# A change to a kernel

A Trainium2 kernel in raw Bass. Each change is traced through the code before it is run; then its result is given, and at the end why.

## The inputs

The reference program's inputs, by name, type and shape:

~~~text
x: float32 [12500, 128]
src: int32 [412500]
dst: int32 [412500]
edge_attr_64: float32 [412500, 64]
edge_weight: float32 [412500]
L0_gnn_W_msg_w: float32 [128, 192]
L0_gnn_W_msg_b: float32 [128]
L0_gnn_W_msg2_w: float32 [128, 128]
L0_gnn_W_msg2_b: float32 [128]
L0_gnn_W_apply_w: float32 [128, 256]
L0_gnn_W_apply_b: float32 [128]
L1_gnn_W_self: float32 [128, 128]
L1_gnn_b_self: float32 [128]
L1_gnn_W_nb: float32 [128, 128]
L1_gnn_b_nb: float32 [128]
L1_gnn_gamma: float32 [128]
L1_gnn_beta: float32 [128]
~~~

## The kernel

This version passes the check below.

~~~python
import concourse.bass as bass
from concourse import mybir
from contextlib import ExitStack
F32 = mybir.dt.float32
BF16 = mybir.dt.bfloat16
I32 = mybir.dt.int32
ALU = mybir.AluOpType
ACT = mybir.ActivationFunctionType
AX = mybir.AxisListType
ds = bass.ds
P = 128
N = 12500
E = 412500
DE = 64
G = 4
TILES_SB = 32
T = -(-E // (P * TILES_SB)) * TILES_SB
EP = T * P
NG = T // G
NBODY = NG // 8
NPOOL = T // TILES_SB
NTF, NREST = divmod(N, P)
NBATCH = -(-(N + P) // (P * G))
NT = NBATCH * G
NP = NT * P
LEN = EP // P
BIG = 3.4028234e38
LN_EPS = 1e-5
NORM_EPS = 1e-9
FILLS = -(-T // 512)
WS = ["wn", "wa1", "w2", "wa2", "wself", "wnb"]
BS = ["b_msg", "b2", "b_apply", "b_self", "b_nb", "gamma", "beta"]
def gnn(nc, x, edge_t, src_ring, dst_halo, dst_tiles, tile_base, weight_flat, mats, we, rows, out):
    p_table = nc.dram_tensor("p_table", (NP, P), F32, kind="Internal").ap()
    h_table = nc.dram_tensor("h_table", (NP, P), F32, kind="Internal").ap()
    ht_rows = nc.dram_tensor("ht_rows", (NBATCH * P, G * P), F32, kind="Internal").ap()
    self_rows = nc.dram_tensor("self_rows", (NP, P), F32, kind="Internal").ap()
    coef_flat = [nc.dram_tensor(n, (EP,), F32, kind="Internal").ap() for n in ("inv_flat", "alpha_flat")]
    with ExitStack() as ctx:
        def sb(name, shape, dt=F32):
            return ctx.enter_context(nc.sbuf_tensor(name, shape, dt))
        def sem(name):
            return ctx.enter_context(nc.semaphore(name))
        acc = sb("acc", [P, NP])
        xq = sb("xq", [P, NT, P])
        work = sb("work", [P, (10 * G + T // P + 1) * P])
        dloc = sb("dloc", [P, T])
        coef = sb("coef", [P, T])
        base = sb("base", [1, T], I32)
        rows_ring = sb("rows_ring", [P, 8 * G, P])
        idx = sb("idx", [P, 2, 4 * G], I32)
        onehot = sb("onehot", [P, 2, G * P])
        wmat = sb("wmat", [P, len(WS), P])
        we_sb = sb("we_sb", [P, P])
        brow = sb("brow", [P, len(BS), P])
        ident = sb("ident", [P, P])
        iota = sb("iota", [P, P])
        ones_b = sb("ones_b", [P, P], BF16)
        bias3 = sb("bias3", [P, 4, P], BF16)
        onec = sb("onec", [P, 1])
        zeroc = sb("zeroc", [P, 1])
        eps = sb("eps", [P, 1])
        stat6 = sb("stat6", [P, NT, 6])
        mean = sb("mean", [P, NT])
        var = sb("var", [P, NT])
        sc_a = sb("sc_a", [P, NT])
        sc_b = sb("sc_b", [P, NT])
        keep = sb("keep", [P, 4])
        rowk = sb("rowk", [1, 4 * P])
        w = {n: wmat[:, i, :] for i, n in enumerate(WS)}
        b = {n: brow[:, i, :] for i, n in enumerate(BS)}
        bias_at = {n: i for i, n in enumerate(("b_msg", "b2", "b_apply", "b_sn"))}
        def bias_rows(n):
            return bias3[:, bias_at[n]:bias_at[n] + 1, :].to_broadcast([P, G, P])
        def over4(n):
            return brow[:, BS.index(n):BS.index(n) + 1, :].to_broadcast([P, G, P])
        def four(ap):
            return ap.rearrange("p (t f) -> p t f", f=P)
        def flat(ap):
            return ap.rearrange("p t f -> p (t f)")
        def tiles(ap):
            return [ap[:, t * P:(t + 1) * P] for t in range(G)]
        def batch(c):
            return ds(c * (G * P), G * P)
        def q_rows(c):
            return xq[:, ds(c * G, G), :]
        def q_tile(c, t):
            return flat(xq[:, ds(c * G + t, 1), :])
        def u_tile(c, t):
            return acc[:, ds(c * (G * P) + t * P, P)]
        def of_tile(arr, c, t):
            return arr[:, ds(c * G + t, 1)]
        def scan_arrays(room):
            halo = room[:, 0:LEN + 2].bitcast(I32)
            eq = room[:, 3 * LEN + 2:3 * LEN + 2 + (LEN + 2) // 2].bitcast(BF16)[:, 0:LEN + 1]
            return halo, room[:, 0:LEN], room[:, LEN + 2:2 * LEN + 2], room[:, 2 * LEN + 2:3 * LEN + 2], eq
        cnt_arrays = scan_arrays(acc)
        soft_arrays = scan_arrays(flat(xq[:, :, :]))
        place = [work[:, 512 * n:512 * n + 512] for n in range(10)]
        stage = four(work[:, 10 * 512:])
        wgt = work[:, 10 * 512:10 * 512 + LEN]
        ef_ring, z_sb, m1t_sb, m2_sb = work[:, 0:2048], place[4:6], place[6:8], place[8:10]
        ring4 = [rows_ring[:, 4 * n:4 * n + 4, :] for n in range(6)]
        normed0, ht0, p_out = ring4[0:2], [flat(r) for r in ring4[2:4]], [flat(r) for r in ring4[4:6]]
        rest, split = flat(rows_ring[:, 24:28, :]), flat(rows_ring[:, 28:30, :]).bitcast(BF16)
        ht_in, sums_in, normed1, h2_out = place[0:2] + place[4:6], place[2:4], place[4:6], place[6:10]
        h2_in, h2t, self_out = place[8:10], place[0:2], place[4:6]
        squares, self_in, fin = place[6:8] + place[2:4], place[4:6] + place[8:10], place[0:2]
        banks = [ctx.enter_context(nc.psum_tensor(f"bank{i}", [P, G * P], F32)) for i in range(8)]
        ps_z, ps_m1t, ps_m2, ps_agg = banks[0:2], banks[2:4], banks[4:6], banks[6:8]
        ps_nb = banks[2:6]
        names = """weights_loaded counts_in_loaded soft_in_loaded tile_arrays_loaded pad_zeroed constants_made
            vector_order pool_order pool_turns vector_turns
            bias_ready var0_ready root0_ready normed0_ready normed0_turned ht0_ready p_in_psum p_ready
            ends_ready ends_turned ends_read carry_ready carry_turned carry_read
            less_max_ready exp_ready scalars_ready scalars_stored
            scalars_staged scalars_turned coef_filled sums_zeroed0 ring_zeroed dloc_ready x_reloaded
            counts_made z_in_psum z_ready m1t_in_psum m1t_ready m2_in_psum m2_ready onehot0_ready sums0_in_psum sums0_added
            x1_sums_copied x1_in_psum x1_added var1_ready root1_ready normed1_ready h2_ready sums_zeroed1
            h2_turned h2t_ready self_in_psum self_ready
            onehot1_ready sums1_in_psum sums1_added
            squares_ready norms_in_psum norm_root_ready nb_sums_copied nb_in_psum u_ready
            unit_arg_ready unit_root_ready var2_ready root2_ready centred_ready scaled_ready fin_ready""".split()
        S = {n: sem(n) for n in names}
        pair_names = "ht_stored p_stored h2_loaded self_stored out_stored edges_loaded idx0_loaded idx1_loaded"
        S2 = {n: [sem(f"{n}_{h}") for h in range(2)] for n in pair_names.split()}
        S2 |= {n: [sem(f"{n}_{h}") for h in range(4)] for n in ("ht_loaded", "h2_stored", "self_loaded")}
        s_x = [sem(f"x_loaded_{n}") for n in range(4)]
        s_rows = [[sem(f"rows{layer}_gathered_{k}") for k in range(8)] for layer in range(2)]
        s_idx = [S2["idx0_loaded"], S2["idx1_loaded"]]
        block = ctx.enter_context(nc.Block())
        def later(c, lag=1):
            return not isinstance(c, int) or c >= lag
        def each(eng, count, body):
            body(0)
            with eng.Fori(1, count) as c:
                body(c)
        def rounds(eng, body, slots, lag=0):
            for c in range(slots):
                body(c, c, 0)
            with eng.Fori(1, NBATCH // slots) as i:
                for h in range(slots):
                    body(slots * i + h, h, i)
            for c in range(NBATCH // slots * slots, NBATCH + lag):
                body(c, c % slots, c // slots)
        def pairs(eng, body, lag=0):
            rounds(eng, body, 2, lag)
        def used(slots, h):
            return (NBATCH - 1 - h) // slots + 1
        def has(c, lag=0):
            return not isinstance(c, int) or 0 <= c - lag < NBATCH
        def before(c, h, i):
            return c - 1, 1 - h, (i if h else i - 1)
        def bodies(eng, body, between=()):
            between = dict(between)
            body(0)
            at = 1
            for stop in [*sorted(between), NBODY]:
                if stop > at:
                    with eng.Fori(at, stop) as i:
                        body(i)
                at = stop
                if stop in between:
                    between[stop]()
            body(NBODY)
        def live(i, k, lag):
            return not isinstance(i, int) or 0 <= 8 * i + k - lag < NG
        class Order:
            def __init__(self, eng, s):
                self.eng, self.s, self.start, self.n = eng, s, 0, 0
            def link(self, ins):
                self.n += 1
                ins.then_inc(self.s, 1)
                self.eng.wait_ge(self.s, self.start + self.n)
            def rounds(self, body, slots):
                start = self.start + self.n
                def counted(c, h, i):
                    self.start, self.n = start + c, 0
                    body(c, h, i)
                    assert self.n == 1
                rounds(self.eng, counted, slots)
                self.start, self.n = start + NBATCH, 0
        STRIDE = 8
        at_step = [1 + STRIDE * (n + 1) for n in range(11)]
        parts = [0, 24, 48, 72, NTF]
        @block.sync
        def _(sp):
            def tiled(table, t0, t1):
                return table[t0 * P:t1 * P, :].rearrange("(t p) f -> p t f", p=P)
            def table_rows(table, c):
                return table[ds(c * (G * P), G * P), :].rearrange("(t p) f -> p t f", p=P)
            sp.dma_start(cnt_arrays[0], dst_halo).then_inc(S["counts_in_loaded"], 16)
            sp.dma_start(xq[:, 0:parts[1], :], tiled(x, 0, parts[1])).then_inc(s_x[0], 16)
            sp.dma_start(brow[:, :, :].rearrange("p k f -> p (k f)"), rows.partition_broadcast(P)).then_inc(S["weights_loaded"], 16)
            for n in range(1, 4):
                sp.dma_start(xq[:, parts[n]:parts[n + 1], :], tiled(x, parts[n], parts[n + 1])).then_inc(s_x[n], 16)
            sp.wait_ge(S["pad_zeroed"], 2)
            sp.dma_start(xq[0:NREST, NTF, :], x[NTF * P:N, :]).then_inc(s_x[3], 16)
            sp.dma_start(wmat[:, :, :], mats.rearrange("k p f -> p k f")).then_inc(S["weights_loaded"], 16)
            sp.dma_start(we_sb[0:DE, :], we).then_inc(S["weights_loaded"], 16)
            sp.dma_start(dloc[:, :].bitcast(I32), dst_tiles).then_inc(S["tile_arrays_loaded"], 16)
            sp.dma_start(coef[:, :].bitcast(I32), tile_base.partition_broadcast(P)).then_inc(S["tile_arrays_loaded"], 16)
            sp.dma_start(base[0:1, :], tile_base.rearrange("(a t) -> a t", a=1)).then_inc(S["tile_arrays_loaded"], 16)
            def store_p(c, h, i):
                if has(c):
                    sp.wait_ge(S["ht0_ready"], c + 1)
                    sp.dma_start(ht_rows[ds(c * P, P), :], ht0[h]).then_inc(S2["ht_stored"][h], 16)
                if has(c, 1):
                    c, h, i = before(c, h, i)
                    sp.wait_ge(S["p_ready"], c + 1)
                    sp.dma_start(table_rows(p_table, c), four(p_out[h])).then_inc(S2["p_stored"][h], 16)
            pairs(sp, store_p, lag=1)
            def store_scalars(n):
                sp.wait_ge(S["scalars_ready"], n + 1)
                tot = (cnt_arrays, soft_arrays)[n][3]
                sp.dma_start(coef_flat[n].rearrange("(p l) -> p l", p=P), tot).then_inc(S["scalars_stored"], 16)
            def stage_scalars(n):
                whole = T // P
                sp.wait_ge(S["scalars_stored"], 16 * n + 16)
                sp.dma_start(stage[:, 0:whole, :], coef_flat[n][0:whole * P * P].rearrange("(b t e) -> t b e", t=P, e=P)).then_inc(S["scalars_staged"], 16)
                sp.dma_start(stage[0:T - whole * P, whole, :], coef_flat[n][whole * P * P:EP].rearrange("(t e) -> t e", e=P)).then_inc(S["scalars_staged"], 16)
            def load_idx(layer, half, h, free):
                if free is not None:
                    sp.wait_ge(free, 4 * half - 4)
                sp.dma_start(idx[:, h, :], src_ring[ds(half, 1), :, :].rearrange("a p t -> (a p) t")).then_inc(s_idx[layer][h], 16)
            def loads0(i):
                for h in range(2):
                    half = 2 * i + h
                    if later(i):
                        load_idx(0, half, h, S["z_ready"])
                    for c in range(2):
                        chunk = 2 * half + c
                        if later(chunk, 2):
                            sp.wait_ge(S["z_in_psum"], 2 * chunk - 2)
                        sp.dma_start(ef_ring[0:DE, c * 1024:(c + 1) * 1024],
                                     edge_t[ds(chunk, 1), :, :].rearrange("a p t -> (a p) t")).then_inc(S2["edges_loaded"][c], 16)
            def load_soft():
                sp.wait_ge(S["coef_filled"], FILLS)
                sp.dma_start(soft_arrays[0], dst_halo).then_inc(S["soft_in_loaded"], 16)
                sp.dma_start(wgt, weight_flat.rearrange("(p l) -> p l", p=P)).then_inc(S["soft_in_loaded"], 16)
            def reload_x():
                sp.wait_ge(S["pad_zeroed"], 3)
                for n in range(4):
                    sp.dma_start(xq[:, parts[n]:parts[n + 1], :], tiled(x, parts[n], parts[n + 1])).then_inc(S["x_reloaded"], 16)
                sp.dma_start(xq[0:NREST, NTF, :], x[NTF * P:N, :]).then_inc(S["x_reloaded"], 16)
            for h in range(2):
                load_idx(0, h, h, None)
            store_scalars(0)
            stage_scalars(0)
            sp.wait_ge(S["ring_zeroed"], 1)
            loads0(0)
            at = 1
            for stop, what in ((2, load_soft), (at_step[-1] + 1, lambda: store_scalars(1)), (at_step[-1] + 5, reload_x), (NPOOL, None)):
                with sp.Fori(at, stop) as i:
                    loads0(i)
                at = stop
                if what:
                    what()
            def load_ht(c, h, i):
                if later(c, 4):
                    sp.wait_ge(S["x1_in_psum"], c - 3)
                elif h < 2:
                    sp.wait_ge(S["z_in_psum"], NG)
                else:
                    sp.wait_ge(S["m1t_in_psum"], NG)
                sp.dma_start(ht_in[h], ht_rows[ds(c * P, P), :]).then_inc(S2["ht_loaded"][h], 16)
            rounds(sp, load_ht, 4)
            sp.wait_ge(S["sums0_added"], T)
            stage_scalars(1)
            for h in range(2):
                load_idx(1, h, h, None)
            def store_h2(c, h, i):
                sp.wait_ge(S["h2_ready"], c + 1)
                sp.dma_start(table_rows(h_table, c), four(h2_out[h])).then_inc(S2["h2_stored"][h], 16)
            rounds(sp, store_h2, 4)
            for h in range(4):
                sp.wait_ge(S2["h2_stored"][h], 16 * used(4, h))
            def beside1(c, h, i):
                if has(c):
                    if later(c, 2):
                        sp.wait_ge(S["h2_turned"], c - 1)
                    sp.dma_start(four(h2_in[h]), table_rows(h_table, c)).then_inc(S2["h2_loaded"][h], 16)
                if has(c, 2):
                    sp.wait_ge(S["self_ready"], c - 1)
                    sp.dma_start(table_rows(self_rows, c - 2), four(self_out[h])).then_inc(S2["self_stored"][h], 16)
                if later(c):
                    for half in range(2):
                        load_idx(1, 2 * c + half, half, S["sums1_in_psum"])
            pairs(sp, beside1, lag=2)
            with sp.Fori(NBATCH + 2, NPOOL) as i:
                for h in range(2):
                    load_idx(1, 2 * i + h, h, S["sums1_in_psum"])
            for h in range(2):
                sp.wait_ge(S2["self_stored"][h], 16 * used(2, h))
            def load_self(c, h, i):
                if later(c, 4):
                    sp.wait_ge(S["u_ready"], c - 3)
                sp.dma_start(four(self_in[h]), table_rows(self_rows, c)).then_inc(S2["self_loaded"][h], 16)
            rounds(sp, load_self, 4)
            def store_out(c, h, i):
                sp.wait_ge(S["fin_ready"], c + 1)
                if isinstance(c, int) and (c + 1) * G > NTF:
                    for t in range(c * G, NTF):
                        sp.dma_start(out[t * P:(t + 1) * P, :], four(fin[h])[:, t - c * G, :]).then_inc(S2["out_stored"][h], 16)
                    sp.dma_start(out[NTF * P:N, :], four(fin[h])[0:NREST, NTF - c * G, :]).then_inc(S2["out_stored"][h], 16)
                else:
                    sp.dma_start(table_rows(out, c), four(fin[h])).then_inc(S2["out_stored"][h], 16)
            pairs(sp, store_out)
            extra = NTF - NTF // G * G
            for h in range(2):
                sp.wait_ge(S2["out_stored"][h], 16 * (used(2, h) + (extra if (NBATCH - 1) % 2 == h else 0)))
        @block.gpsimd
        def _(pool):
            pool.memset(xq[:, NTF:NT, :], 0.0).then_inc(S["pad_zeroed"], 1)
            pool.memset(we_sb[:, :], 0.0).then_inc(S["pad_zeroed"], 1)
            pool.memset(ident[:, :], 0.0).then_inc(S["pool_order"], 1)
            pool.iota(iota[:, :], [[1, P]], base=0, channel_multiplier=0,
                      allow_small_or_imprecise_dtypes=True).then_inc(S["constants_made"], 1)
            pool.memset(ones_b[:, :], 1.0).then_inc(S["constants_made"], 1)
            pool.memset(onec[:, :], 1.0).then_inc(S["constants_made"], 1)
            pool.memset(eps[:, :], LN_EPS).then_inc(S["constants_made"], 1)
            pool.memset(zeroc[:, :], 0.0).then_inc(S["constants_made"], 1)
            pool.wait_ge(S["pool_order"], 1)
            pool.affine_select(out=ident[:, :], in_=ident[:, :], compare_op=ALU.not_equal, fill=1.0,
                               base=0, pattern=[[-1, P]], channel_multiplier=1).then_inc(S["constants_made"], 1)
            pool.memset(ef_ring, 0.0).then_inc(S["ring_zeroed"], 1)
            def gather(layer, table, i):
                for h in range(2):
                    pool.wait_ge(s_idx[layer][h], 16 * i + 16)
                    pool.sem_inc(S["pool_turns"], 1)
                    for k in range(4):
                        for j in range(G):
                            pool.indirect_dma_start(
                                out=rows_ring[:, 16 * h + G * k + j, :], out_offset=None, in_=table[:, :],
                                in_offset=bass.IndirectOffsetOnAxis(ap=idx[:, h, G * k + j:G * k + j + 1], axis=0),
                            ).then_inc(s_rows[layer][4 * h + k], 16)
            pool.wait_ge(S["bias_ready"], 1)
            for h in range(2):
                pool.wait_ge(S2["p_stored"][h], 16 * used(2, h))
                pool.wait_ge(S2["ht_stored"][h], 16 * used(2, h))
            each(pool, NPOOL, lambda i: gather(0, p_table, i))
            with pool.Fori(0, NBATCH) as c:
                pool.wait_ge(S["x1_sums_copied"], c + 1)
                pool.sem_inc(S["pool_turns"], 1)
                pool.tensor_copy(acc[:, batch(c)], zeroc[:, :].to_broadcast([P, G * P])).then_inc(S["sums_zeroed1"], 1)
            for h in range(4):
                pool.wait_ge(S2["h2_stored"][h], 16 * used(4, h))
            each(pool, NPOOL, lambda i: gather(1, h_table, i))
            with pool.Fori(0, NBATCH) as c:
                pool.wait_ge(S["centred_ready"], c + 1)
                pool.sem_inc(S["pool_turns"], 1)
                u4 = four(acc[:, batch(c)])
                pool.tensor_tensor(u4, u4, over4("gamma"), ALU.mult).then_inc(S["scaled_ready"], 1)
        @block.scalar
        def _(act):
            act.wait_ge(S["constants_made"], 6)
            act.wait_ge(S["var0_ready"], 1)
            act.activation(sc_a[:, :], var[:, :], ACT.Sqrt, bias=eps[:, :]).then_inc(S["root0_ready"], 1)
            def table_p(c, h, i):
                if has(c):
                    act.wait_ge(S["normed0_turned"], c + 1)
                    if later(c, 2):
                        act.wait_ge(S["p_in_psum"], c - 1)
                        act.wait_ge(S2["ht_stored"][h], 16 * i)
                    act.activation(ht0[h], ps_z[h][:, :], ACT.Relu).then_inc(S["ht0_ready"], 1)
                if has(c, 1):
                    c, h, i = before(c, h, i)
                    act.wait_ge(S["p_in_psum"], c + 1)
                    if later(c, 2):
                        act.wait_ge(S2["p_stored"][h], 16 * i)
                    act.activation(p_out[h], ps_m1t[h][:, :], ACT.Copy).then_inc(S["p_ready"], 1)
            pairs(act, table_p, lag=1)
            def fill(n):
                for q in range(FILLS):
                    act.wait_ge(S["scalars_turned"], n * FILLS + q + 1)
                    width = min(512, T - 512 * q)
                    act.activation(coef[:, 512 * q:512 * q + width], ps_m1t[q % 2][:, 0:width], ACT.Copy).then_inc(S["coef_filled"], 1)
            act.wait_ge(S["counts_made"], 1)
            at0, at1 = 2 * LEN + 2, 3 * LEN + 2
            for a, b_ in ((0, at0), (at1, NP)):
                act.activation(acc[:, a:b_], zeroc[:, :].to_broadcast([P, b_ - a]), ACT.Copy).then_inc(S["sums_zeroed0"], 1)
            act.wait_ge(S["dloc_ready"], 1)
            act.wait_ge(S["scalars_stored"], 16)
            act.activation(acc[:, at0:at1], zeroc[:, :].to_broadcast([P, at1 - at0]), ACT.Copy).then_inc(S["sums_zeroed0"], 1)
            fill(0)
            def layer0(i):
                for k in range(8):
                    if live(i, k, 1):
                        g, slot = 8 * i + k - 1, (k + 1) % 2
                        act.wait_ge(S["m1t_in_psum"], g + 1)
                        if later(g, 2):
                            act.wait_ge(S["m2_in_psum"], g - 1)
                        act.activation(m1t_sb[slot], ps_m1t[slot][:, :], ACT.Relu).then_inc(S["m1t_ready"], 1)
                    if live(i, k, 2):
                        g, slot = 8 * i + k - 2, k % 2
                        act.wait_ge(S["m2_in_psum"], g + 1)
                        if later(g, 2):
                            act.wait_ge(S["sums0_in_psum"], g - 1)
                        act.activation(m2_sb[slot], ps_m2[slot][:, :], ACT.Relu).then_inc(S["m2_ready"], 1)
            def exponentials():
                act.wait_ge(S["less_max_ready"], 1)
                act.activation(wgt, wgt, ACT.Exp).then_inc(S["exp_ready"], 1)
            bodies(act, layer0, {at_step[4]: exponentials})
            def copy_sums(copied, read):
                def body(c, h, i):
                    if later(c, 2):
                        act.wait_ge(read, c - 1)
                    act.activation(sums_in[h], acc[:, batch(c)], ACT.Copy).then_inc(copied, 1)
                pairs(act, body)
            act.wait_ge(S["z_in_psum"], NG)
            act.wait_ge(S["sums0_added"], T)
            copy_sums(S["x1_sums_copied"], S["x1_in_psum"])
            fill(1)
            act.wait_ge(S["var1_ready"], 1)
            act.activation(sc_a[:, :], var[:, :], ACT.Sqrt, bias=eps[:, :]).then_inc(S["root1_ready"], 1)
            def table_h2(c, h, i):
                act.wait_ge(S["normed1_ready"], c + 1)
                if later(c, 4):
                    act.wait_ge(S2["h2_stored"][h], 16 * i)
                act.activation(h2_out[h], normed1[h % 2], ACT.Relu).then_inc(S["h2_ready"], 1)
            rounds(act, table_h2, 4)
            def self_part(c, h, i):
                act.wait_ge(S["h2_turned"], c + 1)
                if later(c, 2):
                    act.wait_ge(S["self_in_psum"], c - 1)
                act.activation(h2t[h], ps_m1t[h][:, :], ACT.Copy).then_inc(S["h2t_ready"], 1)
                act.wait_ge(S["self_in_psum"], c + 1)
                if later(c, 2):
                    act.wait_ge(S2["self_stored"][h], 16 * i)
                act.activation(self_out[h], ps_m2[h][:, :], ACT.Copy).then_inc(S["self_ready"], 1)
            pairs(act, self_part)
            act.wait_ge(S["sums1_added"], T)
            def norms(c, h, i):
                if later(c, 4):
                    act.wait_ge(S["norms_in_psum"], c - 3)
                act.activation(squares[h], acc[:, batch(c)], ACT.Square).then_inc(S["squares_ready"], 1)
            rounds(act, norms, 4)
            act.wait_ge(S["norms_in_psum"], NBATCH)
            act.activation(sc_a[:, :], ps_z[0][:, 0:NT], ACT.Sqrt).then_inc(S["norm_root_ready"], 1)
            copy_sums(S["nb_sums_copied"], S["nb_in_psum"])
            act.wait_ge(S["unit_arg_ready"], 1)
            act.activation(sc_b[:, :], sc_b[:, :], ACT.Sqrt).then_inc(S["unit_root_ready"], 1)
            act.wait_ge(S["var2_ready"], 1)
            act.activation(sc_a[:, :], sc_a[:, :], ACT.Sqrt, bias=eps[:, :]).then_inc(S["root2_ready"], 1)
        @block.vector
        def _(dve):
            order = Order(dve, S["vector_order"])
            link = order.link
            def row_stats(src, c):
                dve.sem_inc(S["vector_turns"], 1)
                for t in range(G):
                    ins = dve.bn_stats(flat(stat6[:, ds(c * G + t, 1), :]), src(c, t))
                return ins
            def mean_and_var():
                me, se, mo, so = (stat6[:, :, n] for n in (1, 2, 4, 5))
                link(dve.tensor_tensor(mean[:, :], me, mo, ALU.subtract))
                link(dve.tensor_tensor(mean[:, :], mean[:, :], mean[:, :], ALU.mult))
                link(dve.scalar_tensor_tensor(var[:, :], mean[:, :], P / 4.0, se, ALU.mult, ALU.add))
                link(dve.tensor_tensor(var[:, :], var[:, :], so, ALU.add))
                link(dve.tensor_scalar(var[:, :], var[:, :], 1.0 / P, None, ALU.mult))
                link(dve.tensor_tensor(mean[:, :], me, mo, ALU.add))
                link(dve.tensor_scalar(mean[:, :], mean[:, :], 0.5, None, ALU.mult))
            def normalise(dst, src, c, scale):
                for t in range(G):
                    ins = dve.tensor_scalar(dst(t), src(c, t), of_tile(mean, c, t), of_tile(scale, c, t), ALU.subtract, ALU.mult)
                return ins
            link(dve.memset(rowk[:, :], 0.0))
            dve.wait_ge(S["constants_made"], 6)
            carries = [0]
            def scan(dst, mask, data, op0, op1, initial, back):
                way = slice(None, None, -1) if back else slice(None)
                link(dve.tensor_tensor_scan(dst[:, way], mask[:, way], data[:, way], initial, op0, op1))
            def carried_scan(dst, mask, data, op0, op1, initial, back):
                scan(dst, mask, data, op0, op1, initial, back)
                carries[0] += 1
                n = carries[0]
                end = dst[:, 0:1] if back else dst[:, LEN - 1:LEN]
                link(dve.tensor_copy(keep[:, 2:3], end))
                dve.sem_inc(S["ends_ready"], 1)
                dve.wait_ge(S["ends_turned"], n)
                link(dve.tensor_copy(rowk[0:1, 0:2 * P], ps_z[0][0:1, 0:2 * P]))
                dve.sem_inc(S["ends_read"], 1)
                ends, flags = rowk[0:1, 0:P], rowk[0:1, P:2 * P]
                if op0 == ALU.min:
                    link(dve.tensor_scalar(flags, flags, 2.0, -1.0, ALU.mult, ALU.add))
                    link(dve.tensor_scalar(flags, flags, BIG, None, ALU.mult))
                if back:
                    link(dve.tensor_tensor_scan(rowk[0:1, 3 * P:4 * P - 1][:, ::-1], flags[:, 1:P][:, ::-1], ends[:, 1:P][:, ::-1], initial, op0, op1))
                else:
                    link(dve.tensor_tensor_scan(rowk[0:1, 2 * P + 1:3 * P], flags[:, 0:P - 1], ends[:, 0:P - 1], initial, op0, op1))
                dve.sem_inc(S["carry_ready"], 1)
                dve.wait_ge(S["carry_turned"], n)
                link(dve.tensor_copy(keep[:, 3:4], ps_z[1][:, 0:1]))
                dve.sem_inc(S["carry_read"], 1)
                scan(dst, mask, data, op0, op1, keep[:, 3:4], back)
            def equalities(arrays):
                halo, _, _, _, eq = arrays
                link(dve.tensor_tensor(eq, halo[:, 1:LEN + 2], halo[:, 0:LEN + 1], ALU.is_equal))
            def forward(arrays, mask, data, op0, op1, initial):
                carried_scan(arrays[2], mask, data, op0, op1, initial, False)
            def back_over(arrays):
                _, _, fwd, tot, eq = arrays
                same_after = eq[:, 1:LEN + 1]
                link(dve.scalar_tensor_tensor(fwd, same_after, 0.0, fwd, ALU.is_equal, ALU.mult))
                carried_scan(tot, same_after, fwd, ALU.mult, ALU.add, 0.0, True)
            link(dve.memset(keep[:, :], 0.0))
            dve.wait_ge(S["counts_in_loaded"], 16)
            equalities(cnt_arrays)
            cnt_eq = cnt_arrays[4]
            link(dve.tensor_reduce(keep[:, 0:1], cnt_eq[:, 0:LEN], AX.X, ALU.min))
            link(dve.tensor_reduce(keep[:, 1:2], cnt_eq[:, 1:LEN + 1], AX.X, ALU.min))
            forward(cnt_arrays, cnt_eq[:, 0:LEN], onec[:, :].to_broadcast([P, LEN]), ALU.mult, ALU.add, 0.0)
            back_over(cnt_arrays)
            dve.sem_inc(S["counts_made"], 1)
            for n in range(4):
                dve.wait_ge(s_x[n], 16 if n < 3 else 32)
                with dve.Fori(parts[n] // (3 * G), parts[n + 1] // (3 * G)) as c:
                    for third in range(3):
                        row_stats(q_tile, 3 * c + third)
            row_stats(q_tile, NBATCH - 1)
            link(dve.memset(keep[:, 2:3], 0.0))
            mean_and_var()
            dve.sem_inc(S["var0_ready"], 1)
            dve.wait_ge(S["weights_loaded"], 48)
            link(dve.tensor_tensor(b["b_self"], b["b_self"], b["b_nb"], ALU.add))
            biases, bias_parts = flat(brow[:, 0:4, :]), flat(bias3[:, :, :])
            link(dve.tensor_copy(split, biases))
            link(dve.tensor_scalar(bias_parts, split, ident[:, 0:1], None, ALU.mult))
            link(dve.tensor_tensor(rest, biases, split, ALU.subtract))
            for part in (1, 2):
                link(dve.tensor_copy(split, rest))
                link(dve.scalar_tensor_tensor(bias_parts, split, ident[:, part:part + 1], bias_parts, ALU.mult, ALU.add))
                if part == 1:
                    link(dve.tensor_tensor(rest, rest, split, ALU.subtract))
            dve.sem_inc(S["bias_ready"], 1)
            dve.wait_ge(S["root0_ready"], 1)
            link(dve.reciprocal(sc_a[:, :], sc_a[:, :]))
            def norm0(c, h, i):
                if later(c, 2):
                    dve.wait_ge(S["normed0_turned"], c - 1)
                normalise(lambda t: normed0[h][:, t, :], q_tile, c, sc_a).then_inc(S["normed0_ready"], 1)
            pairs(dve, norm0)
            dve.reciprocal(cnt_arrays[3], cnt_arrays[3]).then_inc(S["scalars_ready"], 1)
            dve.wait_ge(S["tile_arrays_loaded"], 48)
            dve.tensor_tensor(dloc[:, :], dloc[:, :].bitcast(I32), coef[:, :].bitcast(I32), ALU.subtract).then_inc(S["dloc_ready"], 1)
            _, lim, fwd, tot, eq = soft_arrays
            same_before = eq[:, 0:LEN]
            def limits():
                dve.wait_ge(S["soft_in_loaded"], 32)
                equalities(soft_arrays)
                link(dve.tensor_scalar(lim, same_before, 2.0, -1.0, ALU.mult, ALU.add))
                link(dve.tensor_scalar(lim, lim, BIG, None, ALU.mult))
            def less_max():
                dve.tensor_tensor(wgt, wgt, tot, ALU.subtract).then_inc(S["less_max_ready"], 1)
            def forward_sums():
                dve.wait_ge(S["exp_ready"], 1)
                forward(soft_arrays, same_before, wgt, ALU.mult, ALU.add, 0.0)
            def invert(n):
                part = tot[:, n * LEN // 4:(n + 1) * LEN // 4]
                link(dve.reciprocal(part, part))
                if n == 3:
                    dve.tensor_tensor(tot, tot, wgt, ALU.mult).then_inc(S["scalars_ready"], 1)
            def clear_last_tiles():
                dve.wait_ge(S["scalars_stored"], 32)
                dve.memset(xq[:, NTF:NT, :], 0.0).then_inc(S["pad_zeroed"], 1)
            steps = [limits,
                     lambda: forward(soft_arrays, lim, wgt, ALU.min, ALU.max, -BIG),
                     lambda: back_over(soft_arrays),
                     less_max,
                     lambda: None,
                     forward_sums,
                     lambda: back_over(soft_arrays),
                     lambda: invert(0), lambda: invert(1), lambda: invert(2), lambda: invert(3)]
            def bases(group):
                _, at = nc.values_load_multi_w_load_instructions(
                    base[0:1, ds(G * group, G)], engines=[mybir.EngineType.DVE], min_val=0, max_val=N,
                    skip_runtime_bounds_check_because="destinations are nodes or N")
                return at
            def sums_and_onehots(i, k, lag_sum, lag_hot, in_psum, added, hot):
                adds, hots = live(i, k, lag_sum), live(i, k, lag_hot)
                gs, gh = 8 * i + k - lag_sum, 8 * i + k - lag_hot
                if adds:
                    at = bases(gs)
                    dve.wait_ge(in_psum, gs + 1)
                for j in range(G):
                    if adds:
                        if later(gs * G + j):
                            dve.wait_ge(added, gs * G + j)
                        win = acc[:, ds(at[j], P)]
                        dve.tensor_tensor(win, win, ps_agg[k % 2][:, j * P:(j + 1) * P], ALU.add).then_inc(added, 1)
                    if hots:
                        t = gh * G + j
                        ins = dve.tensor_scalar(onehot[:, k % 2, j * P:(j + 1) * P], iota[:, :], dloc[:, ds(t, 1)], coef[:, ds(t, 1)],
                                                ALU.is_equal, ALU.mult)
                if hots:
                    ins.then_inc(hot, 1)
            def layer0(i):
                for k in range(8):
                    g, slot = 8 * i + k, k % 2
                    if live(i, k, 0):
                        dve.wait_ge(S["z_in_psum"], g + 1)
                        dve.wait_ge(s_rows[0][k], 64 * i + 64)
                        if later(g, 2):
                            dve.wait_ge(S["m1t_in_psum"], g - 1)
                        dve.tensor_tensor(four(z_sb[slot]), four(ps_z[slot][:, :]),
                                          rows_ring[:, G * k:G * k + G, :], ALU.add).then_inc(S["z_ready"], 1)
                    sums_and_onehots(i, k, 4, 2, S["sums0_in_psum"], S["sums0_added"], S["onehot0_ready"])
            dve.wait_ge(S["coef_filled"], FILLS)
            dve.wait_ge(S["sums_zeroed0"], 3)
            bodies(dve, layer0, [*zip(at_step, steps), (at_step[-1] + 3, clear_last_tiles)])
            dve.wait_ge(S["x_reloaded"], 80)
            def x1(c, h, i):
                dve.wait_ge(S["x1_in_psum"], c + 1)
                ins = dve.tensor_tensor(q_rows(c), q_rows(c), four(ps_z[h][:, :]), ALU.add)
                link(ins)
                dve.sem_inc(S["x1_added"], 1)
                row_stats(q_tile, c)
            order.rounds(x1, 2)
            link(dve.memset(keep[:, 2:3], 0.0))
            mean_and_var()
            dve.sem_inc(S["var1_ready"], 1)
            dve.wait_ge(S["root1_ready"], 1)
            link(dve.reciprocal(sc_a[:, :], sc_a[:, :]))
            def norm1(c, h, i):
                if later(c, 2):
                    dve.wait_ge(S["h2_ready"], c - 1)
                normalise(lambda t: four(normed1[h])[:, t, :], q_tile, c, sc_a).then_inc(S["normed1_ready"], 1)
            pairs(dve, norm1)
            def layer1(i):
                for k in range(8):
                    sums_and_onehots(i, k, 2, 0, S["sums1_in_psum"], S["sums1_added"], S["onehot1_ready"])
            dve.wait_ge(S["coef_filled"], 2 * FILLS)
            dve.wait_ge(S["sums_zeroed1"], NBATCH)
            dve.sem_inc(S["vector_turns"], 1)
            def beside1(i):
                layer1(i)
                dve.tensor_tensor(q_rows(i), q_rows(i), over4("beta"), ALU.add)
            each(dve, NBATCH, beside1)
            with dve.Fori(NBATCH, NBODY) as i:
                layer1(i)
            layer1(NBODY)
            dve.wait_ge(S["norm_root_ready"], 1)
            link(dve.tensor_scalar(sc_a[:, :], sc_a[:, :], NORM_EPS, None, ALU.add))
            link(dve.reciprocal(sc_a[:, :], sc_a[:, :]))
            def u_rows(c, h, i):
                if has(c):
                    dve.wait_ge(S["nb_in_psum"], c + 1)
                    dve.wait_ge(S2["self_loaded"][h], 16 * i + 16)
                for t in range(G) if has(c) else ():
                    ins = dve.scalar_tensor_tensor(u_tile(c, t), ps_nb[h][:, t * P:(t + 1) * P], of_tile(sc_a, c, t),
                                                   four(self_in[h])[:, t, :], ALU.mult, ALU.add)
                if has(c):
                    ins.then_inc(S["u_ready"], 1)
                if has(c, 1):
                    dve.wait_ge(S["u_ready"], c)
                    row_stats(u_tile, c - 1)
            rounds(dve, u_rows, 4, lag=1)
            link(dve.memset(keep[:, 2:3], 0.0))
            mean_and_var()
            link(dve.tensor_tensor(sc_b[:, :], mean[:, :], mean[:, :], ALU.mult))
            link(dve.tensor_tensor(sc_b[:, :], sc_b[:, :], var[:, :], ALU.add))
            dve.tensor_scalar(sc_b[:, :], sc_b[:, :], P / 4.0, None, ALU.mult).then_inc(S["unit_arg_ready"], 1)
            dve.wait_ge(S["unit_root_ready"], 1)
            link(dve.tensor_scalar(sc_b[:, :], sc_b[:, :], NORM_EPS, None, ALU.add))
            link(dve.reciprocal(sc_b[:, :], sc_b[:, :]))
            link(dve.tensor_scalar(sc_b[:, :], sc_b[:, :], 0.5, None, ALU.mult))
            link(dve.tensor_tensor(sc_a[:, :], sc_b[:, :], sc_b[:, :], ALU.mult))
            dve.tensor_tensor(sc_a[:, :], sc_a[:, :], var[:, :], ALU.mult).then_inc(S["var2_ready"], 1)
            dve.wait_ge(S["root2_ready"], 1)
            link(dve.reciprocal(sc_a[:, :], sc_a[:, :]))
            link(dve.tensor_tensor(sc_a[:, :], sc_a[:, :], sc_b[:, :], ALU.mult))
            def last(c, h, i):
                if has(c):
                    normalise(lambda t: u_tile(c, t), u_tile, c, sc_a).then_inc(S["centred_ready"], 1)
                if has(c, 2):
                    dve.wait_ge(S["scaled_ready"], c - 1)
                    if later(c, 4):
                        dve.wait_ge(S2["out_stored"][h], 16 * (i - 1))
                    dve.tensor_tensor(four(fin[h]), four(acc[:, batch(c - 2)]), q_rows(c - 2), ALU.add).then_inc(S["fin_ready"], 1)
            last(0, 0, 0)
            last(1, 1, 0)
            last(2, 0, 1)
            last(3, 1, 1)
            with dve.Fori(2, NBATCH // 2) as i:
                for h in range(2):
                    last(2 * i + h, h, i)
            for c in range(NBATCH // 2 * 2, NBATCH + 2):
                last(c, c % 2, c // 2)
        @block.tensor
        def _(pe):
            def turn(dst, src):
                for d, s in zip(tiles(dst), src):
                    ins = pe.transpose(d, s, ident[:, :])
                return ins
            def products(dst, pairs_of, bias=None):
                if bias is not None:
                    pe.matmul(four(dst), ones_b[:, :], bias_rows(bias), start=True, stop=False)
                for t in range(G):
                    for n, (left, right) in enumerate(pairs_of):
                        ins = pe.matmul(tiles(dst)[t], left[t], right[t] if isinstance(right, list) else right,
                                        start=bias is None and n == 0,
                                        stop=n == len(pairs_of) - 1 and (bias is None or t == G - 1))
                return ins
            def carry(n, back, groups):
                if groups:
                    pe.wait_ge(S["z_ready"], groups)
                pe.wait_ge(S["ends_ready"], n)
                pe.matmul(ps_z[0][0:1, 0:P], keep[:, 2:3], ident[:, :], start=True, stop=True)
                pe.matmul(ps_z[0][0:1, P:2 * P], keep[:, back:back + 1], ident[:, :], start=True, stop=True).then_inc(S["ends_turned"], 1)
                pe.wait_ge(S["carry_ready"], n)
                at = (3 if back else 2) * P
                pe.matmul(ps_z[1][:, 0:1], rowk[0:1, at:at + P], onec[0:1, 0:1], start=True, stop=True).then_inc(S["carry_turned"], 1)
                pe.wait_ge(S["ends_read"], n)
                pe.wait_ge(S["carry_read"], n)
            pe.wait_ge(S["constants_made"], 6)
            carry(1, 0, 0)
            carry(2, 1, 0)
            pe.wait_ge(S["weights_loaded"], 48)
            pe.wait_ge(S["bias_ready"], 1)
            def table_p(c, h, i):
                if has(c):
                    pe.wait_ge(S["normed0_ready"], c + 1)
                    if later(c, 2):
                        pe.wait_ge(S["ht0_ready"], c - 1)
                    turn(ps_z[h][:, :], [normed0[h][:, t, :] for t in range(G)]).then_inc(S["normed0_turned"], 1)
                if has(c, 1):
                    c, h, i = before(c, h, i)
                    pe.wait_ge(S["ht0_ready"], c + 1)
                    if later(c, 2):
                        pe.wait_ge(S["p_ready"], c - 1)
                    products(ps_m1t[h][:, :], [(tiles(ht0[h]), w["wn"])], "b_msg").then_inc(S["p_in_psum"], 1)
            pairs(pe, table_p, lag=1)
            def fill(n):
                pe.wait_ge(S["scalars_staged"], 32 * n + 32)
                for q in range(FILLS):
                    if n * FILLS + q > 1:
                        pe.wait_ge(S["coef_filled"], n * FILLS + q - 1)
                    for j in range(4 * q, min(4 * q + 4, T // P + 1)):
                        h = min(P, T - j * P)
                        ins = pe.transpose(ps_m1t[q % 2][:, (j % 4) * P:(j % 4) * P + h], stage[0:h, j, :], ident[0:h, 0:h])
                    ins.then_inc(S["scalars_turned"], 1)
            fill(0)
            pe.wait_ge(S["coef_filled"], FILLS)
            def layer0(i):
                for k in range(8):
                    if live(i, k, 0):
                        g, slot, c = 8 * i + k, k % 2, k // 2 % 2
                        pe.wait_ge(S2["edges_loaded"][c], 32 * i + 16 * (k // 4) + 16)
                        if later(g, 2):
                            pe.wait_ge(S["z_ready"], g - 1)
                        at = c * 1024 + slot * 512
                        products(ps_z[slot][:, :], [(tiles(ef_ring[:, at:at + 512]), we_sb[:, :])]).then_inc(S["z_in_psum"], 1)
                    if live(i, k, 1):
                        g, slot = 8 * i + k - 1, (k + 1) % 2
                        pe.wait_ge(S["z_ready"], g + 1)
                        if later(g, 2):
                            pe.wait_ge(S["m1t_ready"], g - 1)
                        turn(ps_m1t[slot][:, :], tiles(z_sb[slot])).then_inc(S["m1t_in_psum"], 1)
                    if live(i, k, 2):
                        g, slot = 8 * i + k - 2, k % 2
                        pe.wait_ge(S["m1t_ready"], g + 1)
                        if later(g, 2):
                            pe.wait_ge(S["m2_ready"], g - 1)
                        products(ps_m2[slot][:, :], [(tiles(m1t_sb[slot]), w["w2"])], "b2").then_inc(S["m2_in_psum"], 1)
                    if live(i, k, 3):
                        g, slot = 8 * i + k - 3, (k + 1) % 2
                        pe.wait_ge(S["m2_ready"], g + 1)
                        pe.wait_ge(S["onehot0_ready"], g + 1)
                        if later(g, 2):
                            pe.wait_ge(S["sums0_added"], 4 * g - 4)
                        products(ps_agg[slot][:, :], [(tiles(m2_sb[slot]), tiles(onehot[:, slot, :]))]).then_inc(S["sums0_in_psum"], 1)
            between = {}
            for n, (step, back) in enumerate(((1, 0), (2, 1), (5, 0), (6, 1))):
                between[at_step[step]] = lambda n=n, back=back, step=step: carry(3 + n, back, 8 * at_step[step])
            bodies(pe, layer0, between)
            def x1(c, h, i):
                pe.wait_ge(S2["ht_loaded"][h], 16 * i + 16)
                pe.wait_ge(S["x1_sums_copied"], c + 1)
                if later(c, 2):
                    pe.wait_ge(S["x1_added"], c - 1)
                products(ps_z[h % 2][:, :], [(tiles(ht_in[h]), w["wa1"]), (tiles(sums_in[h % 2]), w["wa2"])], "b_apply").then_inc(S["x1_in_psum"], 1)
            rounds(pe, x1, 4)
            fill(1)
            pe.wait_ge(S["coef_filled"], 2 * FILLS)
            def layer1(i):
                for k in range(8):
                    if live(i, k, 0):
                        g, slot = 8 * i + k, k % 2
                        pe.wait_ge(s_rows[1][k], 64 * i + 64)
                        pe.wait_ge(S["onehot1_ready"], g + 1)
                        if later(g, 2):
                            pe.wait_ge(S["sums1_added"], 4 * g - 4)
                        products(ps_agg[slot][:, :], [([rows_ring[:, G * k + j, :] for j in range(G)], tiles(onehot[:, slot, :]))]).then_inc(S["sums1_in_psum"], 1)
            def beside1(c, h, i):
                pe.wait_ge(S2["h2_loaded"][h], 16 * i + 16)
                if later(c, 2):
                    pe.wait_ge(S["h2t_ready"], c - 1)
                turn(ps_m1t[h][:, :], tiles(h2_in[h])).then_inc(S["h2_turned"], 1)
                layer1(c)
                pe.wait_ge(S["h2t_ready"], c + 1)
                if later(c, 2):
                    pe.wait_ge(S["self_ready"], c - 1)
                products(ps_m2[h][:, :], [(tiles(h2t[h]), w["wself"])], "b_sn").then_inc(S["self_in_psum"], 1)
            pairs(pe, beside1)
            with pe.Fori(NBATCH, NBODY) as i:
                layer1(i)
            def norms(c, h, i):
                pe.wait_ge(S["squares_ready"], c + 1)
                for t in range(G):
                    ins = pe.matmul(ps_z[0][:, ds(c * G + t, 1)], squares[h][:, t * P:(t + 1) * P], onec[:, :], start=True, stop=True)
                ins.then_inc(S["norms_in_psum"], 1)
            rounds(pe, norms, 4)
            def neighbours(c, h, i):
                pe.wait_ge(S["nb_sums_copied"], c + 1)
                if later(c, 4):
                    pe.wait_ge(S["u_ready"], c - 3)
                products(ps_nb[h][:, :], [(tiles(sums_in[h % 2]), w["wnb"])]).then_inc(S["nb_in_psum"], 1)
            rounds(pe, neighbours, 4)
_ARGS = ["x", "edge_t", "src_ring", "dst_halo", "dst_tiles", "tile_base", "weight_flat", "mats", "we", "rows"]
def kernel(x, src, dst, edge_attr_64, edge_weight, L0_gnn_W_msg_w, L0_gnn_W_msg_b, L0_gnn_W_msg2_w, L0_gnn_W_msg2_b,
           L0_gnn_W_apply_w, L0_gnn_W_apply_b, L1_gnn_W_self, L1_gnn_b_self, L1_gnn_W_nb, L1_gnn_b_nb, L1_gnn_gamma,
           L1_gnn_beta):
    import numpy as np
    import concourse.bacc as bacc
    from concourse.bass_utils import run_bass_kernel_spmd as run
    c = np.ascontiguousarray
    pad = EP - E
    dst_pad = np.pad(np.asarray(dst), (0, pad), constant_values=N)
    src_pad = np.pad(np.asarray(src), (0, pad))
    ends = np.pad(dst_pad, 1, constant_values=-1)
    edges = np.pad(np.asarray(edge_attr_64), ((0, pad), (0, 0)))
    wm, wa = np.asarray(L0_gnn_W_msg_w), np.asarray(L0_gnn_W_apply_w)
    arrays = {
        "x": c(x),
        "edge_t": c(edges.reshape(EP // 1024, 1024, DE).transpose(0, 2, 1)),
        "src_ring": c(src_pad.reshape(T // 16, 16, P).transpose(0, 2, 1)),
        "dst_halo": np.stack([ends[p * LEN:p * LEN + LEN + 2] for p in range(P)]),
        "dst_tiles": c(dst_pad.reshape(T, P).T),
        "tile_base": c(dst_pad.reshape(T, P)[:, 0]),
        "weight_flat": np.pad(np.asarray(edge_weight), (0, pad)),
        "mats": np.stack([wm[:, :P].T, wa[:, :P].T, np.asarray(L0_gnn_W_msg2_w).T, wa[:, P:].T,
                          np.asarray(L1_gnn_W_self), np.asarray(L1_gnn_W_nb)]),
        "we": c(wm[:, P:].T),
        "rows": np.concatenate([np.asarray(v) for v in (L0_gnn_W_msg_b, L0_gnn_W_msg2_b, L0_gnn_W_apply_b, L1_gnn_b_self,
                                                        L1_gnn_b_nb, L1_gnn_gamma, L1_gnn_beta)]),
    }
    nc = bacc.Bacc("TRN2", target_bir_lowering=False, num_devices=1)
    ins = [nc.dram_tensor(f"in_{n}", arrays[n].shape, mybir.dt.from_np(arrays[n].dtype), kind="ExternalInput").ap() for n in _ARGS]
    out = nc.dram_tensor("rows_out", (N, P), F32, kind="ExternalOutput").ap()
    gnn(nc, *ins, out)
    r = run(nc, [{f"in_{n}": arrays[n] for n in _ARGS}], core_ids=[0])
    return r.results[0]["rows_out"]
~~~

## The check

Each version is built for the chip and then run in the instruction-level simulator with its race detector on. The run must end, and the outputs must be finite and agree with the reference within bounds. A version can fail by a data race, a semaphore race, a deadlock, NaN or inf, wrong values, a read of memory that it has not written, or a refusal by the build. The simulator fills memory that was never written with NaN and refuses most reads of bytes that still belong to an earlier tile.

## Change 1, to the kernel above

~~~diff
--- before.py
+++ after.py
@@ -431,12 +431,15 @@
             pairs(act, self_part)
             act.wait_ge(S["sums1_added"], T)
             def norms(c, h, i):
-                if later(c, 4):
-                    act.wait_ge(S["norms_in_psum"], c - 3)
-                act.activation(squares[h], acc[:, batch(c)], ACT.Square).then_inc(S["squares_ready"], 1)
-            rounds(act, norms, 4)
-            act.wait_ge(S["norms_in_psum"], NBATCH)
-            act.activation(sc_a[:, :], ps_z[0][:, 0:NT], ACT.Sqrt).then_inc(S["norm_root_ready"], 1)
+                if has(c):
+                    if later(c, 4):
+                        act.wait_ge(S["norms_in_psum"], c - 3)
+                    act.activation(squares[h], acc[:, batch(c)], ACT.Square).then_inc(S["squares_ready"], 1)
+                if has(c, 2):
+                    act.wait_ge(S["norms_in_psum"], c - 1)
+                    at = (h + 2) % 4 * G
+                    act.activation(sc_a[:, ds((c - 2) * G, G)], ps_z[0][:, at:at + G], ACT.Sqrt).then_inc(S["norm_root_ready"], 1)
+            rounds(act, norms, 4, lag=2)
             copy_sums(S["nb_sums_copied"], S["nb_in_psum"])
             act.wait_ge(S["unit_arg_ready"], 1)
             act.activation(sc_b[:, :], sc_b[:, :], ACT.Sqrt).then_inc(S["unit_root_ready"], 1)
@@ -639,7 +642,7 @@
             with dve.Fori(NBATCH, NBODY) as i:
                 layer1(i)
             layer1(NBODY)
-            dve.wait_ge(S["norm_root_ready"], 1)
+            dve.wait_ge(S["norm_root_ready"], NBATCH)
             link(dve.tensor_scalar(sc_a[:, :], sc_a[:, :], NORM_EPS, None, ALU.add))
             link(dve.reciprocal(sc_a[:, :], sc_a[:, :]))
             def u_rows(c, h, i):
@@ -806,8 +809,10 @@
                 layer1(i)
             def norms(c, h, i):
                 pe.wait_ge(S["squares_ready"], c + 1)
+                if later(c, 4):
+                    pe.wait_ge(S["norm_root_ready"], c - 3)
                 for t in range(G):
-                    ins = pe.matmul(ps_z[0][:, ds(c * G + t, 1)], squares[h][:, t * P:(t + 1) * P], onec[:, :], start=True, stop=True)
+                    ins = pe.matmul(ps_z[0][:, h * G + t:h * G + t + 1], squares[h][:, t * P:(t + 1) * P], onec[:, :], start=True, stop=True)
                 ins.then_inc(S["norms_in_psum"], 1)
             rounds(pe, norms, 4)
             def neighbours(c, h, i):
~~~

### Trace

1. The diff, hunk by hunk.
- Scalar queue, `norms`: the single `Sqrt` over `ps_z[0][:, 0:NT]` becomes one `Sqrt` per batch, two trips late. It touches `squares[h]` (`place[6:8] + place[2:4]`), `acc`, `ps_z[0]` (bank 0), `sc_a`, `squares_ready`, `norms_in_psum` and `norm_root_ready`. `rounds` gets `lag=2`.
- Vector queue: the wait on `norm_root_ready` goes from 1 to `NBATCH`.
- Tensor queue, `norms`: a wait `norm_root_ready >= c - 3` from batch 4 on. The output column becomes `h * G + t` in place of `c * G + t`, so 16 columns of bank 0 are used in place of 100.

2. Constants. `NBATCH = -(-(12500 + 128) // 512)` is 25, `NT` is 100 and `NP` is 12800. With `slots` 4, `rounds` runs c = 0..3 unrolled, then `Fori(1, 6)` with c = 4i + h = 4..23, then `range(24, 25 + lag)`. The Scalar queue therefore ends with c = 24, 25, 26 and h = 0, 1, 2. The Tensor queue has no lag and ends at c = 24, h = 0.

3. Do the columns match? The Tensor queue writes batch b into columns 4·(b % 4) to 4·(b % 4) + 3. The Scalar queue at trip c reads batch c - 2 at `at = (h + 2) % 4 * G`.
- c = 2, h = 2: at = 0, batch 0, slot 0.
- c = 3: at = 4, batch 1, slot 1.
- Middle, c = 13, h = 1: at = 12, batch 11, slot 3.
- c = 25, h = 1: at = 12, batch 23, slot 3.
- c = 26, h = 2: at = 0, batch 24, slot 0.
The destination `ds((c - 2) * G, G)` runs from 0 (c = 2) to 96..99 (c = 26), inside `NT` = 100. All 100 columns of `sc_a` are written once. Mapping and bounds are right.

4. Is the data there when read? At trip c the Scalar queue waits for `norms_in_psum >= c - 1`, which the Tensor queue reaches on the last matmul of batch c - 2. For c = 2 the value is 1, from batch 0. For c = 26 it is 25, from batch 24. The increment sits on a matmul, so it fires on completion, and matmuls complete in order. The bytes read have been written.

5. Is a slot overwritten before it is read? Batch 4 writes columns 0:4 after `norm_root_ready >= 1`, which is the `Sqrt` of batch 0. Batch 24 waits for 21, the `Sqrt` of batch 20, same slot 0. Only the Scalar queue increments this semaphore, so the count names the batch. The bytes of each slot are protected.

6. Can the new wait close a cycle? The Scalar queue at c = 4 waits for `norms_in_psum >= 1`, squares batch 4, then waits for 3 and roots batch 2. The Tensor queue at c = 4 needs `squares_ready >= 5` and `norm_root_ready >= 1`. The root of batch 0 was issued at c = 2, before that square. At c = 26 the Scalar queue waits for 25, whose batch 24 needs 25 squares and root count 21, reached at c = 22. Everything advances; no deadlock.

7. Does dropping `act.wait_ge(S["norms_in_psum"], NBATCH)` expose `sums_in`? `copy_sums` writes `place[2:4]`, which is `squares[2:4]`, read by the norm matmuls. The last lagged trip waits for `norms_in_psum >= 25`, so all those reads are over first. The Vector engine waits for 25 increments of `norm_root_ready`, so it sees the whole of `sc_a`. Earlier `sc_a` readers in `norm1` precede `layer1` on the Vector queue, and the Scalar queue has passed `sums1_added >= T`. This closes.

8. Now bank 0 itself. All slots lie in `ps_z[0]`, a tensor of [128, 512] fp32, which is one 2 KiB bank. In the old code the single `Sqrt` came after all 25 batches, so no matmul could write the bank while the Scalar engine read it. Is that still so?
Trip c = 2 on the Scalar queue:
`act.activation(squares[h], ...).then_inc(S["squares_ready"], 1)` brings the count to 3. Then comes `act.wait_ge(S["norms_in_psum"], 1)` and the `Sqrt` reading bank 0 columns 0:4.
Trip c = 2 on the Tensor queue: `pe.wait_ge(S["squares_ready"], 3)`, no root wait because `later(2, 4)` is false, then four matmuls into bank 0 columns 8:12.
Nothing makes the `Sqrt` of batch 0 wait for batch 2's matmuls, as it needs only count 1. Nothing makes those matmuls wait for that `Sqrt`, as their first root wait is at c = 4.

9. Does the later root wait order the pair in the steady state? Trip c = 13: the matmuls of batch 13 need `squares_ready >= 14` and `norm_root_ready >= 10`, which is the root of batch 9. The Scalar queue has roots of batches 10 and 11 still possible. At that trip its `Sqrt` of batch 11 needs only `norms_in_psum >= 12`, so batch 13's matmuls in columns 4:8 and the read of columns 12:16 have no order in either direction. The wait guards the same slot four batches back, not the bank.

10. Are disjoint columns enough? Both accesses span all 128 partitions, so all four quadrants of the bank are shared. The Trainium skill's PSUM page says a TensorE write and a ScalarE read in the same bank and quadrant collide even at disjoint columns. It adds that the hardware neither stalls nor arbitrates, and that readers can get wrong data. Its rule is to guard by bank and quadrant, not by address. The four-column slots do not help.

11. Is the overlap likely in time as well as unordered? The square's completion that raises `squares_ready` to c + 1 releases the Tensor queue for batch c. The Scalar queue's very next instruction is the `Sqrt` of batch c - 2, whose count normally arrived during the square. Both start off the same event and the pattern repeats for c = 2 to 24. Overlap is the normal schedule.

12. The remaining points. `start=True` on each matmul clears bits of the bank, not data, and each output column is a complete single matmul, so values in other slots stand. The `Sqrt` operands are PSUM fp32 into SBUF fp32 on the Scalar engine, which may read PSUM. The bank's former readers in `x1` finished long before, through `sums1_added`.

13. Weighing. Indices, counts, slot reuse and the progress of the queues are all sound. The fault is the Scalar read of bank 0 running beside Tensor writes to other columns of that bank, unordered from c = 2 on and overlapping on the ordinary schedule. Wrong values would only follow from it. The forecast is a failure by a PSUM bank conflict between the `Sqrt` in `norms` and the norm matmuls.

Verdict before the run: it fails with a data race (chance of passing: 10 in 100).

### Result

The version failed with a data race.

~~~text
PsumBankConflict: PSUM bank conflict (core 0): Activation READ(bank0) and the earlier PE WRITE(bank0) both use PSUM bank 0, partitions 0-31, and nothing orders them: the earlier instruction is PE instruction #17725 and engine Activation is only synchronized with PE instructions through #17717.
Prior Instruction I-17040 :  PE Matmult out=[dt.float32@bank0_set+11:[[512, 128], [1, 1]]] in=[dt.float32@onec_set:[[1, 128], [1, 1]], dt.float32@work_set+1408:[[8448, 128], [1, 128]]] start_tensor_calc=True stop_tensor_calc=True tile_size=(128, 128) tile_position=(0, 0)  update:S[norms_in_psum]++1
Current Instruction I-1687 : ACT Activation wait:S[norms_in_psum]>=1 out=[dt.float32@sc_a_set:[[100, 128], [1, 4]]] in=[dt.float32@bank0_set:[[512, 128], [1, 4]], 0, 1, 0] func=ActivationFunctionType.Sqrt  update:S[norm_root_ready]++1
~~~

## Trying a fix

Step 8 found it: I-1687 is the `Sqrt` of batch 0, waiting only for `norms_in_psum` >= 1. I-17040 writes bank 0 column 11, batch 2's fourth column; #17717 to #17725 spans eight PE instructions. Each slot needs its own bank, which preserves the overlap.

~~~diff
--- before.py
+++ after.py
@@ -110,4 +110,5 @@
         ps_z, ps_m1t, ps_m2, ps_agg = banks[0:2], banks[2:4], banks[4:6], banks[6:8]
         ps_nb = banks[2:6]
+        ps_norm = ps_z + ps_agg
         names = """weights_loaded counts_in_loaded soft_in_loaded tile_arrays_loaded pad_zeroed constants_made
             vector_order pool_order pool_turns vector_turns
@@ -438,6 +439,5 @@
                 if has(c, 2):
                     act.wait_ge(S["norms_in_psum"], c - 1)
-                    at = (h + 2) % 4 * G
-                    act.activation(sc_a[:, ds((c - 2) * G, G)], ps_z[0][:, at:at + G], ACT.Sqrt).then_inc(S["norm_root_ready"], 1)
+                    act.activation(sc_a[:, ds((c - 2) * G, G)], ps_norm[(h + 2) % 4][:, 0:G], ACT.Sqrt).then_inc(S["norm_root_ready"], 1)
             rounds(act, norms, 4, lag=2)
             copy_sums(S["nb_sums_copied"], S["nb_in_psum"])
@@ -813,5 +813,5 @@
                     pe.wait_ge(S["norm_root_ready"], c - 3)
                 for t in range(G):
-                    ins = pe.matmul(ps_z[0][:, h * G + t:h * G + t + 1], squares[h][:, t * P:(t + 1) * P], onec[:, :], start=True, stop=True)
+                    ins = pe.matmul(ps_norm[h][:, t:t + 1], squares[h][:, t * P:(t + 1) * P], onec[:, :], start=True, stop=True)
                 ins.then_inc(S["norms_in_psum"], 1)
             rounds(pe, norms, 4)
~~~

Batch b is read after `norms_in_psum` >= b + 1, and batch b + 4, the next writer of its bank, waits for `norm_root_ready` >= b + 1. Banks 6 and 7 are new here; their Vector reads end before `sums1_added` reaches `T`, which precedes every square and so every norm matmul. `neighbours` keeps banks 2 to 5. No count or space changes. A hidden fault elsewhere in the lagged trips is the small remaining risk. Chance of passing: 93 in 100.

The patched version passed the check.

The pass confirms that the `Sqrt` reads and the norm matmuls stay apart once each slot has its own bank; the patched version was not run on a chip. The patch cures the fault and keeps the lagged roots, at the price of three more banks held. The forecast's "Banks 6 and 7 are new here" leaves out bank 1, also new to `norms`; its last Vector reads, in `x1`, precede `sums1_added` too.

## Why change 1 failed

The rule that decides the case is the Trainium skill's PSUM page: two engines must be kept apart by bank and quadrant, even at disjoint columns. Before the change, `act.wait_ge(S["norms_in_psum"], NBATCH)` put the single `Sqrt` behind every norm matmul, so all 25 batches could share `ps_z[0]`. On a chip (not run), the page says overlapping accesses raise `PSUM_COLLISION` and can return wrong data.

The trace in hindsight. The forecast before the first run was right, and step 8 decided it. One slip is in step 9: "roots of batches 10 and 11 still possible". At `squares_ready >= 14`, square 13 is done, and the root of batch 10 stands before it on the Scalar queue, which the skill calls strict FIFO. The open roots are those of batch 11 and of batch 12, since the latter needs only `norms_in_psum >= 13` and so is not ordered against batch 13's matmuls either. The finding there is unaffected. Step 11's "Overlap is the normal schedule" is likely, but no timing was printed. The patched version keeps the change's waits as they were and changes only where the slots lie, and its pass bears out steps 3 to 7 on indices, slot reuse and progress.

To carry over. When one late PSUM read is split into per-batch reads running beside matmuls, check that slots whose read and write have no order between them lie in different banks (or quadrants), since a wait that guards one slot's columns does not guard the rest of its bank.
